# A change to a kernel

A Trainium2 kernel in raw Bass. Each change is traced through the code before it is run; then its result is given, and at the end why.

## The inputs

From the reference program:

~~~python
kernel_name = 'mk_adaln_ffn_d2_seqx_r8_6ee376'
~~~

The reference program's inputs, by name, type and shape:

~~~text
x: float32 [32, 128, 128]
fside_BxS_0: float32 [32, 128]
cond_1024: float32 [32, 128]
L0_cond_coeffs: float32 [3, 3, 3]
L0_ffn_Wg: float32 [128, 8]
L0_ffn_bg: float32 [8]
L0_ffn_W1: float32 [8, 128, 256]
L0_ffn_b1: float32 [8, 256]
L0_ffn_W2: float32 [8, 256, 128]
L0_ffn_b2: float32 [8, 128]
L1_cond_Wx: float32 [128, 128]
L1_cond_Wh: float32 [128, 128]
L1_cond_b: float32 [128]
L1_ffn_ln_scale: float32 [128]
L1_ffn_ln_bias: float32 [128]
L1_ffn_gate_w: float32 [8, 128]
L1_ffn_Wg: float32 [8, 128, 256]
L1_ffn_Wu: float32 [8, 128, 256]
L1_ffn_Wd: float32 [8, 256, 128]
L1_ffn_sWg: float32 [128, 256]
L1_ffn_sWu: float32 [128, 256]
L1_ffn_sWd: float32 [256, 128]
~~~

## The kernel

This version passes the check below. Parts that the changes do not touch are left out, as marked.

~~~python
from contextlib import ExitStack
import concourse.bass as bass
from concourse import mybir
ALU = mybir.AluOpType
ACT = mybir.ActivationFunctionType
F32 = mybir.dt.float32
F32R = mybir.dt.float32r
I32 = mybir.dt.int32
U32 = mybir.dt.uint32
AX_X = mybir.AxisListType.X
P = 128
B, T, D = 32, 128, 128
E, HID, TOPK = 8, 256, 2
NC = HID // P
STEPS = 16
BLK = STEPS * B
# ... lines 17 to 24 stand in the diff
ROW_GATE, ROW_LNS, ROW_LNB, ROW_CB, ROW_H0 = 0, 8, 9, 10, 32
SPLIT = 6
ALL_SLOTS, FULL_SLOTS = TOPK * TOK // P + E - 1, 40
assert FULL_SLOTS <= TOPK * SPLIT * BLK // P - (E - 1)
SLOTS = ALL_SLOTS, FULL_SLOTS, ALL_SLOTS - FULL_SLOTS
SHARED_SLOTS = NT
READ = 4
# ... lines 32 to 35 left out
ROW = D + 2
# ... lines 37 to 40 left out
STATE_RING, SILU_RING, ACT_RING = 4, 3, 4
CONSTS = {}
for _name, _size in (("ident", P), ("tri", P), ("ones", P), ("center", P), ("ramp", E), ("region", E), ("ids", GT * TOPK),
                     ("dest", max(LAYER_SLOTS)), ("full", TOK // P), ("upto", E * E), ("slot", max(WIDE)), ("power", NT), ("pad", ROW)):
    CONSTS[_name] = slice(sum(s.stop - s.start for s in CONSTS.values()),
                          sum(s.stop - s.start for s in CONSTS.values()) + _size)
# ... lines 47 to 56 left out
POST_AT = {"logits": 2, "one": 3, "two": 5, "gates": 8, "rows": 9, "ranks": 11, "blocks": 14, "slots": 16}
RANKS_ROW = POST_AT["ranks"] + AHEAD - SHARED_SLOTS
SCATTER_AT, PADS_AT = range(0, 2 * NT * TOPK), 32
# ... lines 60 to 63 left out
    return 2 * n
def step_col(s):
    return (s % 4) * P + (s // 4) * B
def ring_uses(place, size, count):
# ... lines 68 to 73 stand in the diff
    def __call__(self, ins):
        self.n += 1
        ins.then_inc(self.sem, 1)
        self.eng.wait_ge(self.sem, self.n)
def constant_tables():
    import numpy as np
    p, c = np.arange(P)[:, None], np.zeros((P, CONST_COLS), np.float32)
    c[:, CONSTS["ident"]] = np.eye(P)
    c[:, CONSTS["tri"]] = p < np.arange(P)
    c[:, CONSTS["ones"]] = 1.0
    c[:, CONSTS["center"]] = np.eye(P) - 1.0 / D
    c[:, CONSTS["ramp"]] = E - np.arange(E)
    c[:, CONSTS["region"]] = REGION * np.arange(E)
    t, k = np.divmod(np.arange(GT * TOPK), TOPK)
    c[:, CONSTS["ids"]] = t // NT * BLK + p * NT + t % NT + k * TOK
    c[:, CONSTS["dest"]] = TOPK * TOK + P * np.arange(max(LAYER_SLOTS)) + p
    c[:, CONSTS["full"]] = P * np.arange(TOK // P)
    c[:, CONSTS["upto"]] = np.tril(np.ones((E, E))).reshape(-1)
# ... lines 92 to 95 left out
def build(nc, consts, x, fside_BxS_0, cond_1024, L0_cond_coeffs, L0_ffn_Wg, L0_ffn_bg, L0_ffn_W1, L0_ffn_b1,
# ... lines 97 to 100 left out
    with ExitStack() as ctx:
        def sb(name, shape, dt=F32):
            return ctx.enter_context(nc.sbuf_tensor(name, shape, dt))
# ... lines 104 to 109 left out
        def carve(buf, *shapes):
            at = 0
            for shape in shapes:
                size = 1
                for s in shape:
                    size *= s
                part, at = buf[:, at:at + size], at + size
                if len(shape) == 2:
                    part = part.rearrange("p (a b) -> p a b", a=shape[0])
                elif len(shape) == 4:
                    part = part.rearrange("p (a b c d) -> p a b c d", a=shape[0], b=shape[1], c=shape[2])
                yield part
        banks = ctx.enter_context(nc.psum_tensor("banks", [P, 8, BLK], F32))
        poly_ps = [banks[:, k, :] for k in (0, 1, 2, 3, 5)]
        turn_x_ps, bank_c, bank_b = banks[:, 6, :], banks[:, 4, :], banks[:, 7, :]
        param_ps, logit_ps = bank_b[:, 2 * P:3 * P], bank_b[:, P:2 * P]
# ... lines 126 to 138 left out
        wgate0, gate_b0 = sb("wgate0", [P, E]), sb("gate_b0", [P, E])
        gate_b1, wgate1, wgate1c = sb("gate_b1", [P, E]), sb("wgate1", [P, E]), sb("wgate1c", [P, E])
        prow, pcol, lnb_tile = sb("prow", [P, P]), sb("pcol", [P, P]), sb("lnb_tile", [P, P])
        const_sb = sb("const_sb", [P, CONST_COLS])
        const = {k: const_sb[:, s] for k, s in CONSTS.items()}
        ident = const["ident"]
        coef, xpow = sb("coef", [96, 9]), sb("xpow", [96, D])
        ypow, scond, delta = sb("ypow", [96, 2, T]), sb("scond", [96, 3, T]), sb("delta", [96, B])
        hT, base = sb("hT", [P, (NB + 1) * BLK]), sb("base", [P, NB, BLK])
        parts_buf = sb("parts", [P, NB * TOPK * BLK])
        parts = parts_buf.rearrange("p (n k t) -> p n k t", n=NB, k=TOPK)
        sfac_buf, xT, hrow0 = carve(parts_buf, (3, BLK), (2, BLK), (2, GT, TOPK, ROW))
        sfac = sfac_buf[0:96, :, :]
        stream = sb("stream", [P, 3 * BLK])
        x1T, zt, z = (stream[:, k * BLK:(k + 1) * BLK] for k in range(3))
        hrow1, silu_out, gated, work = carve(first_w, (3, NT, TOPK, ROW), (2, BLK), (2, BLK), (1, 3 * BLK))
# ... lines 155 to 157 left out
        state_hi, state_lo = sb("state_hi", [P, STATE_RING, P], F32R), sb("state_lo", [P, STATE_RING, P], F32R)
        rt = {k: sb("rt_" + k, [P, GT, E]) for k in ("logit", "score", "one1", "d2", "two", "mask", "rank", "pick0", "pick1")}
        rt.update({k: sb("rt_" + k, [P, GT, E + 1]) for k in ("d", "th", "num", "den", "e")})
        rs = {k: sb("rs_" + k, [P, GT]) for k in ("m1", "s1", "s2", "sum", "top", "den", "inv")}
        picks = rt["pick0"], rt["pick1"]
        unused = sb("unused", [P, 1])
# ... lines 164 to 172 stand in the diff
        over, used = sb("over", [P, E]), sb("used", [P, E + 1])
        counts, ends, blocks = sb("counts", [P, E]), sb("ends", [P, E]), sb("blocks", [P, E])
        tables = [sb(f"table{k}", [P, PADS_AT_COL[k] + E], I32) for k in range(3)]
        rows = [next(carve(buf, (ROWS_RING, ROW))) for buf in (hT[:, BLK:], wgu)]
        silu_row, act_row, act_col = (sb(name, [P, size, HID]) for name, size in (
            ("silu_row", SILU_RING), ("act_row", ACT_RING), ("act_col", ACT_RING)))
        y_row, = carve(stream, (OUT_RING, D))
        y_dest = sb("y_dest", [P, OUT_RING], U32)
        state0 = sb("state0", [P, STATE_RING, P])
# ... lines 182 to 188 left out
        (x_turned, x_copied, poly_ready, poly_taken, z_ready, z_turned, z_copied, logits_ready) = [
            sem(s) for s in ("x_turned", "x_copied", "poly_ready", "poly_taken", "z_ready", "z_turned", "z_copied", "logits_ready")]
        rank_ready, rank_taken = by_layer("rank_ready"), by_layer("rank_taken")
        d_ready, th_ready, chosen_ready, gates_ready, pos_ready = [
            by_layer(s) for s in ("d_ready", "th_ready", "chosen_ready", "gates_ready", "pos_ready")]
# ... lines 194 to 196 left out
        scattered = [[[sem(f"scattered{k}{q}{pick}") for pick in range(TOPK)] for q in range(2 + k)] for k in range(2)]
# ... lines 198 to 203 left out
            by_layer(s) for s in ("turned", "state_ready", "up_ready", "slot_act", "act_turned", "act_copied", "result_ready", "y_ready")]
        one_added, summed = sem("one_added"), sem("summed")
        rows_in = [sem(f"rows_in{s}") for s in range(ROWS_RING)]
# ... lines 207 to 212 stand in the diff
            return layer and {SPLIT - 1: 1, NB - 1: 2}.get(n)
        def table_values(eng, d, at, count, most):
            return nc.values_load_multi_w_load_instructions(
                tables[d][0:1, bass.ds(at, count)], engines=[eng.engine], min_val=0, max_val=most,
                skip_runtime_bounds_check_because="the vector engine clamped the table's values")[1]
        def shared(w, part, c):
            return w[:, part * HID + c * P:part * HID + (c + 1) * P]
        x_quarters = x.rearrange("b (n q r) d -> q b n (r d)", n=NB, q=4)
        y_quarters = out.rearrange("b (n q r) d -> q b n (r d)", n=NB, q=4)
        result_rows = [r[0:TOPK * TOK, :].rearrange("(k n p r) d -> n p k (r d)", k=TOPK, n=NB, r=NT) for r in results]
        block = ctx.enter_context(nc.Block())
        @block.sync
        def _(sp):
            def load_x(first, blocks):
                for q in range(4):
                    sp.dma_start(base[q * B:(q + 1) * B, first:first + blocks, :], x_quarters[q][:, first:first + blocks, :]).then_inc(
                        x_in[first], 16)
            def finish_regions(d):
                sp.wait_ge(ends_ready[d], 1)
                for row in table_values(sp, d, PADS_AT_COL[d], E, PAD_ROWS - P):
                    sp.dma_start(regions[min(d, 1)][bass.ds(row, P), :], const["pad"]).then_inc(pads_done[d], 16)
            def slot_rows(d, middle=lambda: None):
                layer, start = min(d, 1), SLOTS[1] if d == 2 else 0
                sp.wait_ge(table_ready[d], 1)
                for j in range(SLOTS[d]):
# ... lines 238 to 247 stand in the diff
                    if r >= ROWS_RING:
                        sp.wait_ge(y_ready[layer], layer * SHARED_SLOTS + r - ROWS_RING + 1)
                    s = r % ROWS_RING
# ... lines 251 to 253 left out
            def results_landed(layer, count):
                for s in range(OUT_RING):
                    sp.wait_ge(results_out[s], 16 * (earlier(layer, s, OUT_RING) + ring_uses(s, OUT_RING, count)))
            def load_parts(n):
                sp.dma_start(parts[:, n, :, :], result_rows[1][n]).then_inc(parts1_in[n], 16)
            def load_weights():
                sp.dma_start(w1.rearrange("p (e h) -> p e h", e=E), L0_ffn_W1.rearrange("e d h -> d e h")).then_inc(w1_in, 16)
                for c in range(NC):
                    sp.dma_start(w2.rearrange("p (e c d) -> p e c d", c=NC, d=D)[:, :, c, :],
# ... lines 263 to 284 left out
            sp.dma_start(gate_b0[:, :], L0_ffn_bg.rearrange("(o e) -> o e", o=1).partition_broadcast(P).squeeze(1)).then_inc(small_in, 16)
# ... lines 286 to 290 left out
            for layer, d in ((0, 0), (1, 2)):
                sp.dma_start(regions[layer][PAD_ROWS:PAD_ROWS + P, :], const["pad"]).then_inc(pads_done[d], 16)
# ... lines 293 to 296 left out
            with sp.Fori(1, NB) as n:
                sp.wait_ge(parts0_in, 16 * n)
                sp.dma_start(parts[:, bass.ds(n, 1), :, :].squeeze(1), result_rows[0][bass.ds(n, 1)].squeeze(0)).then_inc(parts0_in, 16)
# ... lines 300 to 311 left out
        def _(pool):
            pool.memset(prow[:, :], 0.0).then_inc(cleared, 1)
            def factor(n, c):
                if n:
                    pool.wait_ge(poly_ready, 3 * n - c)
                src = scond[:, c, n * STEPS:(n + 1) * STEPS].rearrange("p (q r) -> p r q", q=4)
                pool.tensor_tensor(
                    sfac[:, c, :].rearrange("p (r q b) -> p r q b", r=4, q=4),
                    src.unsqueeze(3).to_broadcast([96, 4, 4, B]),
                    delta[:, :].unsqueeze(1).unsqueeze(1).to_broadcast([96, 4, 4, B]),
# ... lines 322 to 338 stand in the diff
            def scatter1(m):
                n, i = divmod(m, NT * TOPK)
                if i == 0:
                    pool.wait_ge(b_free, b_use(n) + 1)
                    pool.wait_ge(pos_ready[1], n + 1)
                    pool.sem_inc(scatter_go, 1)
                if n < SPLIT:
                    pool.wait_ge(h_done, scatter_step(m) + 1)
                send(1, n, *divmod(i, TOPK))
            def inv_std(n):
                pool.wait_ge(var_ready, n + 1)
                pool.tensor_tensor(rstd[:, :], var[:, :], const["power"], ALU.pow).then_inc(rstd_ready, 1)
# ... lines 351 to 353 left out
            def send_result(layer, r):
                s = r % OUT_RING
                pool.wait_ge(y_ready[layer], layer * SHARED_SLOTS + r + 1)
# ... lines 357 to 363 stand in the diff
                scatter0(g)
            for r in range(LAYER_SLOTS[0]):
                send_result(0, r)
# ... lines 367 to 371 left out
            for i in range(1, NB):
# ... lines 373 to 375 left out
                while m < SPLIT * NT * TOPK and scatter_step(m) < STEPS * (i + 1) + VAR_STEP:
# ... lines 377 to 379 left out
            for r in range(LAYER_SLOTS[1]):
                if r in SCATTER_AT:
                    scatter1(SPLIT * NT * TOPK + SCATTER_AT.index(r))
                send_result(1, r)
        @block.scalar
        def _(act):
            for a in range(3):
                act.dma_start(ypow[a * B:(a + 1) * B, 0, :], cond_1024).then_inc(cond_in, 16)
            for a in range(3):
                act.dma_start(coef[a * B:(a + 1) * B, :],
                              L0_cond_coeffs[a].rearrange("b c -> (b c)").unsqueeze(0).to_broadcast([B, 9])).then_inc(cond_in, 16)
# ... lines 391 to 394 left out
            def copy_x(n):
                act.wait_ge(x_turned, n + 1)
                if n >= 2:
# ... lines 398 to 415 stand in the diff
                cols_e = slice(e * 2 * HID, (e + 1) * 2 * HID)
                nc.scalar.copy(wgu_hi[:, cols_e], wgu[:, cols_e]).then_inc(wgu_cast, 1)
            def copy_turned0(j):
# ... lines 419 to 421 left out
                nc.scalar.copy(state0[:, j % STATE_RING, :], turned_ps[:, j % 2, 0:P]).then_inc(state_ready[0], 1)
# ... lines 423 to 427 left out
            def copy_act(layer, j):
# ... lines 429 to 431 left out
                nc.scalar.copy(act_col[:, j % ACT_RING, :], act_turned_ps[:, j % 2, 0:HID]).then_inc(act_copied[layer], 1)
# ... lines 433 to 448 left out
            def copy_x1(n):
                act.wait_ge(x1_turned, n + 1)
                nc.scalar.copy(x1T, bank_c).then_inc(x1_copied, 1)
            def copy_rows(n, p, k):
                if k == 0:
                    act.wait_ge(b_ready, b_use(n) + 1)
                    if n >= 3:
                        for pick in range(TOPK):
                            act.wait_ge(scattered[1][n % 3][pick], 16 * NT * (n // 3))
                ins = nc.scalar.copy(hrow1[:, n % 3, :, k, 0:D], bank_b.rearrange("p (t d) -> p t d", t=NT))
                if k == TOPK - 1:
                    ins.then_inc(b_free, 1)
# ... lines 461 to 479 left out
            def round_turned(r):
# ... lines 481 to 485 left out
                nc.scalar.copy(state_hi[:, r % STATE_RING, :], turned_ps[:, r % 2, 0:P]).then_inc(high_ready, 1)
# ... lines 487 to 491 left out
            def slots1():
                last, lag, count = NB - 1, ACT_LAG[1], SHARED_SLOTS + LAYER_SLOTS[1]
                for k in range(TOPK):
# ... lines 495 to 502 left out
                    if q == POST_AT["two"]:
                        router_tanh(1, last)
                for q in range(count - lag, count):
# ... lines 506 to 519 stand in the diff
                for n in nexts:
# ... lines 521 to 528 stand in the diff
            load_tables(ACT.Silu)
            copy_x1(0)
            for i in range(NB):
                stream_body(i, i % 2)
# ... lines 533 to 538 left out
        def _(dve):
            link = Chain(dve, dve_chain)
            def per_tile(v, n):
                return v[:, 0:n].unsqueeze(2).to_broadcast([P, n, E])
            def per_expert(v, n):
                return v[:, :].unsqueeze(1).to_broadcast([P, n, E])
            def factor(n, c):
                dve.wait_ge(poly_ready, 3 * n - c)
                src = scond[:, c, n * STEPS:(n + 1) * STEPS].rearrange("p (q r) -> p r q", q=4)
                dve.tensor_tensor(
                    sfac[:, c, :].rearrange("p (r q b) -> p r q b", r=4, q=4),
                    src.unsqueeze(3).to_broadcast([96, 4, 4, B]),
                    delta[:, :].unsqueeze(1).unsqueeze(1).to_broadcast([96, 4, 4, B]),
                    ALU.mult).then_inc(sfac_ready, 1)
            def factors(n):
                for c in (2, 1, 0):
                    factor(n, c)
            def condition(n):
                xb = xT[:, n % 2, :]
                dve.wait_ge(x_copied, n + 1)
                p2, p1, p0 = (poly_ps[(3 * n + k) % len(poly_ps)] for k in range(3))
                dve.wait_ge(poly_ready, 3 * n + 1)
                dve.tensor_tensor(zt, p2, xb, ALU.mult).then_inc(poly_taken, 1)
                dve.wait_ge(poly_ready, 3 * n + 2)
                dve.wait_ge(poly_taken, 2 * n + 1)
                dve.tensor_tensor(zt, p1, zt, ALU.add).then_inc(poly_taken, 1)
                dve.wait_ge(poly_taken, 2 * n + 2)
                link(dve.tensor_tensor(zt, zt, xb, ALU.mult))
                dve.wait_ge(poly_ready, 3 * n + 3)
                if n:
                    dve.wait_ge(logits_ready, n)
# ... lines 570 to 578 stand in the diff
                    ins = dve.bn_stats(stats[:, t, :], hrow1[:, n % 3, t, 0, 0:D])
                link(ins)
                for t in range(NT):
                    ins = dve.bn_aggr(moments[:, t, :], stats[:, t, :])
                link(ins)
                dve.tensor_scalar(var[:, :], moments[:, :, 1:2].squeeze(2), LN_EPS, None, ALU.add).then_inc(var_ready, 1)
            def logits1(n):
                use = b_use(n) + 1
                dve.wait_ge(b_ready, use + 1)
                dve.wait_ge(rstd_ready, n + 1)
                logit = rt["logit"][:, 0:NT, :]
                dve.tensor_tensor(logit, bank_b[:, 0:NT * E].rearrange("p (t e) -> p t e", e=E),
                                  per_tile(rstd, NT), ALU.mult).then_inc(b_free, 1)
# ... lines 592 to 598 stand in the diff
                link(dve.tensor_tensor(d, logit, per_tile(rs["m1"], tiles), ALU.subtract))
                link(dve.scalar_tensor_tensor(out=score, in0=d, scalar=0.0, in1=per_expert(const["ramp"], tiles), op0=ALU.is_ge, op1=ALU.mult))
                link(dve.tensor_reduce(rs["s1"][:, 0:tiles], score, AX_X, ALU.max))
                link(dve.tensor_tensor(one1, score, per_tile(rs["s1"], tiles), ALU.is_equal))
                link(dve.scalar_tensor_tensor(out=d2, in0=one1, scalar=NEG, in1=d, op0=ALU.mult, op1=ALU.add))
# ... lines 604 to 610 stand in the diff
                link(dve.tensor_reduce(rs["s2"][:, 0:tiles], score, AX_X, ALU.max))
                link(dve.tensor_tensor(two, score, per_tile(rs["s2"], tiles), ALU.is_equal))
                mask = rt["mask"]
                if layer == 0:
                    dve.tensor_tensor(mask[:, 0:tiles, :], one1, two, ALU.add).then_inc(chosen_ready[0], 1)
                else:
                    link(dve.tensor_tensor(mask[:, 0:tiles, :], one1, two, ALU.add))
                    now, after = before[n % 2], before[1 - n % 2]
                    for t in range(NT - 1):
                        link(dve.tensor_tensor(now[:, t + 1, :], now[:, t, :], mask[:, t, :], ALU.add))
                    dve.tensor_tensor(after[:, 0, :], now[:, NT - 1, :], mask[:, NT - 1, :], ALU.add).then_inc(chosen_ready[1], 1)
                    dve.wait_ge(chosen_ready[1], n + 1)
            def choose(layer, n):
# ... lines 624 to 630 stand in the diff
                link(dve.tensor_scalar(den, th, -1.0, 1.0, ALU.mult, ALU.add))
                dve.reciprocal(den, den)
                link(dve.tensor_scalar(num, th, 1.0, None, ALU.add))
                link(dve.tensor_tensor(e, num, den, ALU.mult))
                dve.tensor_scalar(rs["top"][:, 0:tiles], e2, 1.0, None, ALU.add)
                link(dve.tensor_reduce(rs["sum"][:, 0:tiles], rt["e"][:, 0:tiles, 0:E], AX_X, ALU.add))
                link(dve.scalar_tensor_tensor(out=rs["den"][:, 0:tiles], in0=rs["sum"][:, 0:tiles], scalar=(EPS0, EPS1)[layer],
# ... lines 638 to 659 stand in the diff
                                  per_expert(const["region"], tiles), ALU.add).then_inc(rank_taken[layer], 1)
                d = counted_after(layer, n)
                if d:
                    dve.tensor_scalar(counts[:, :], count_ps[d], 1.0 - P if d == 1 else 0.0, None, ALU.add).then_inc(count_taken, 1)
                    dve.wait_ge(count_taken, d)
                if layer == 0:
                    link(dve.tensor_reduce(new_choices[:, :], rt["mask"][:, 0:tiles, :].rearrange("p t e -> p e t"), AX_X, ALU.add))
                dve.wait_ge(rank_taken[layer], n + 1)
                for k, chosen in enumerate(("one1", "two")):
                    ins = dve.tensor_tensor(picks[k][:, 0:tiles, :], rank, rt[chosen][:, 0:tiles, :], ALU.mult)
                link(ins)
                if layer == 0 and n < NG - 1:
                    dve.tensor_tensor(choices[:, :], choices[:, :], new_choices[:, :], ALU.add)
# ... lines 673 to 679 stand in the diff
                    link(dve.tensor_copy(counts[:, :], count_ps[0]))
                link(dve.tensor_tensor(ends[:, :], counts[:, :], const["region"], ALU.add))
                dve.tensor_copy(tables[d][:, PADS_AT_COL[d]:], ends[:, :]).then_inc(ends_ready[d], 1)
                dve.wait_ge(ends_ready[d], 1)
            def find_blocks(d):
                by_full = [P, E, TOK // P]
                filled, upto_v, _, _ = temporaries(d)
                link(dve.tensor_tensor(filled[:, :, :], counts[:, :].unsqueeze(2).to_broadcast(by_full),
                                       const["full"].unsqueeze(1).to_broadcast(by_full), ALU.is_gt))
                link(dve.tensor_reduce(blocks[:, :], filled[:, :, :], AX_X, ALU.add))
                if d == 2:
                    link(dve.tensor_tensor(blocks[:, :], blocks[:, :], used[:, 0:E], ALU.subtract))
                link(dve.tensor_tensor(upto_v[:, :, :], blocks[:, :].unsqueeze(1).to_broadcast([P, E, E]),
                                       const["upto"].rearrange("p (a b) -> p a b", a=E), ALU.mult))
                link(dve.tensor_reduce(ends[:, :], upto_v[:, :, :], AX_X, ALU.add))
                if d == 1:
                    link(dve.tensor_scalar(over[:, :], ends[:, :], -float(FULL_SLOTS), 0.0, ALU.add, ALU.max))
                    link(dve.tensor_tensor(used[:, 0:E], blocks[:, :], over[:, :], ALU.subtract))
                    link(dve.tensor_scalar(used[:, 0:E], used[:, 0:E], 0.0, None, ALU.max))
                if d == 2:
                    link(dve.tensor_tensor(blocks[:, :], blocks[:, :], used[:, 0:E], ALU.add))
                    link(dve.tensor_tensor(blocks[:, :], blocks[:, :], used[:, 1:E + 1], ALU.subtract))
            def make_table(d):
                by_slot = [P, WIDE[d], E]
                _, _, passed, per_slot = temporaries(d)
# ... lines 705 to 725 left out
            def gate_result(layer, r, e=None):
# ... lines 727 to 736 left out
                dve.tensor_scalar(y, result, gate, None, ALU.mult).then_inc(y_ready[layer], 1)
# ... lines 738 to 757 left out
            def multiply(n, c):
# ... lines 759 to 763 left out
                dve.tensor_tensor(gated[:, c, :], silu_out[:, c, :], pair_ps[:, 1, :], ALU.mult).then_inc(prod_done, 1)
# ... lines 765 to 796 left out
            def multiply_slot(q):
# ... lines 798 to 800 left out
                dve.tensor_tensor(act_row[:, q % ACT_RING, :], silu_row[:, q % SILU_RING, :], up_ps[:, q % 2, HID:2 * HID],
                                  ALU.mult).then_inc(slot_act[1], 1)
            def add_shared_slot(q):
                dve.wait_ge(result_ready[1], q + 1)
                tile = base[:, NB - 1, q * P:(q + 1) * P]
                dve.tensor_tensor(tile, result_ps[:, q % 2, 0:D], tile, ALU.add).then_inc(y_ready[1], 1)
# ... lines 807 to 846 left out
            dve.memset(choices[:, :], 0.0)
# ... lines 848 to 850 left out
            link(dve.tensor_tensor(ypow[:, 1, :], ypow[:, 0, :], ypow[:, 0, :], ALU.mult))
            dve.tensor_tensor(xpow[64:96, :], xpow[64:96, :], xpow[64:96, :], ALU.mult)
            for c in range(3):
                link(dve.tensor_scalar(scond[:, c, :], ypow[:, 0, :], coef[:, 3 + c:4 + c], coef[:, c:c + 1], ALU.mult, ALU.add))
            for c in range(3):
                link(dve.scalar_tensor_tensor(out=scond[:, c, :], in0=ypow[:, 1, :], scalar=coef[:, 6 + c:7 + c],
                                              in1=scond[:, c, :], op0=ALU.mult, op1=ALU.add))
            dve.wait_ge(consts_in, 16)
            for g in range(3):
# ... lines 860 to 886 stand in the diff
            dve.wait_ge(gate1_ready, 1)
            dve.tensor_copy(gate_b1[:, :], gate1_ps[:, 0:E])
            dve.tensor_copy(wgate1c[:, :], gate1_ps[:, E:2 * E]).then_inc(gate1_taken, 1)
            for e in range(E):
                dve.wait_ge(wgu_cast, e + 1)
                cols_e = slice(e * 2 * HID, (e + 1) * 2 * HID)
# ... lines 893 to 903 left out
        def _(pe):
            def mm(dst, w, v, start=True, stop=True, **kw):
                return nc.tensor.matmul(dst, w, v, start=start, stop=stop, **kw)
            def turn(bank, tiles, ready):
                for t, tile in enumerate(tiles):
                    ins = nc.tensor.transpose(bank[:, t * P:(t + 1) * P], tile, ident)
                ins.then_inc(ready, 1)
            def turn_x(n):
                pe.wait_ge(x_in[load_of(n)], 4 * 16)
                if n:
                    pe.wait_ge(x_copied, n)
                turn(turn_x_ps, [base[:, n, t * P:(t + 1) * P] for t in range(NT)], x_turned)
            def polynomial(n):
                for c in (2, 1, 0):
                    pe.wait_ge(sfac_ready, 3 * n + 3 - c)
                    k = 3 * n + 2 - c
                    if k >= len(poly_ps):
                        last, power = divmod(k - len(poly_ps), 3)
                        pe.wait_ge(*((z_ready, last + 1) if power == 2 else (poly_taken, 2 * last + power + 1)))
                    mm(poly_ps[k % len(poly_ps)], xpow[:, :], sfac[:, c, :]).then_inc(poly_ready, 1)
            def rows_and_logits(n):
                pe.wait_ge(z_ready, n + 1)
# ... lines 926 to 948 stand in the diff
                pe.wait_ge(chosen_ready[1], n + 1)
                if n < NB - 1:
                    pe.wait_ge(rank_taken[1], n)
                    pe.wait_ge(x1_copied, min(n + 2 if n < SPLIT - 1 else n + 3, NB))
                if n == SPLIT:
                    pe.wait_ge(count_taken, 1)
                mm(dst, const["tri"], rt["mask"][:, 0:NT, :].rearrange("p t e -> p (t e)"), stop=False, skip_group_check=True)
                if d:
                    mm(count_ps[d], const["ones"], before[1 - n % 2][:, 0, :], start=False, skip_group_check=True)
# ... lines 958 to 964 stand in the diff
                s = r % ROWS_RING
                pe.wait_ge(rows_in[s], 16 * (earlier(layer, s, ROWS_RING) + r // ROWS_RING + 1))
                if r >= 2:
# ... lines 968 to 973 left out
                nc.tensor.transpose(turned_ps[:, r % 2, 0:P], rows[layer][:, s, 0:D], ident).then_inc(turned[layer], 1)
            def hidden_slot(j, e):
# ... lines 976 to 978 left out
                mm(up_ps[:, j % 2, 0:HID], state0[:, j % STATE_RING, :], w1[:, bass.ds(e * HID, HID)]).then_inc(up_ready[0], 1)
            def gate_and_up(q, e):
# ... lines 981 to 985 left out
                mm(up_ps[:, q % 2, :], state_hi[:, s, :], wgu_hi[:, expert], stop=False)
                mm(up_ps[:, q % 2, :], state_hi[:, s, :], wgu_lo[:, expert], start=False, stop=False)
                mm(up_ps[:, q % 2, :], state_lo[:, s, :], wgu_hi[:, expert], start=False).then_inc(up_ready[1], 1)
            def shared_gate_and_up(q):
# ... lines 990 to 993 left out
                mm(up_ps[:, q % 2, :], hT[:, hcols(NB - 1, q * P, P)], sw_raw[:, 0:2 * HID]).then_inc(up_ready[1], 1)
# ... lines 995 to 1001 left out
            def slot_down(layer, j, w, at):
# ... lines 1003 to 1007 left out
                for c in range(NC):
                    ins = mm(result_ps[:, j % 2, 0:D], act_col[:, j % ACT_RING, c * P:(c + 1) * P],
                             w[:, bass.ds(at + c * P, P)], start=(c == 0), stop=(c == NC - 1))
                ins.then_inc(result_ready[layer], 1)
# ... lines 1012 to 1071 left out
            def rnn_step(n, p, s):
                pe.wait_ge(h_done, STEPS * n + s + 1)
                prev = hT[:, hcols(n, step_col(s - 1), B)] if s else hT[:, hcols(n - 1, step_col(STEPS - 1), B)]
                mm(rnn_ps[:, p, step_col(s):step_col(s) + B], wh[:, :], prev, start=False, stop=True,
                   skip_group_check=True).then_inc(rnn_ready, 1)
# ... lines 1077 to 1081 left out
            def logits1(n, tiles):
                if tiles[0] == 0:
                    pe.wait_ge(b_free, b_use(n) + 1)
                for t in tiles:
                    ins = mm(bank_b[:, t * E:(t + 1) * E], hT[:, hcols(n, t * P, P)], wgate1c[:, :])
                if tiles[-1] == NT - 1:
                    ins.then_inc(b_ready, 1)
            def pair(n, c, part, k):
                w = NC * n + c
                if k == 0 and w:
                    pe.wait_ge((silu_done, prod_done)[part], w)
                off = k * BLK // 2
                ins = mm(pair_ps[:, part, off:off + BLK // 2], shared(sw_raw, part, c), hT[:, hcols(n, off, BLK // 2)])
                if k:
                    ins.then_inc(pair_ready, 1)
            def down1(n, p, c, tiles):
# ... lines 1098 to 1101 left out
                for t in tiles:
                    tile = slice(t * P, (t + 1) * P)
                    ins = mm(acc[:, p, tile], gated[:, c, tile], shared(sw_raw, 2, c), start=(c == 0 and t == 0),
                             stop=(c == NC - 1), skip_group_check=True)
                if tiles[-1] == NT - 1:
                    ins.then_inc(down1_done, 1)
# ... lines 1108 to 1111 left out
            def stream_body(i, p):
                post, ahead = i > 0, i + 1 < NB
                for s in range(STEPS):
# ... lines 1115 to 1119 left out
                    if 2 <= i <= SPLIT and s == RANKS_AT:
                        ranks1(i - 2)
                    if post:
                        for c in range(NC):
                            for part in range(2):
                                if s in PAIR_AT[c][part]:
                                    pair(i - 1, c, part, PAIR_AT[c][part].index(s))
                        if s in LOGIT1_AT:
                            k = LOGIT1_AT.index(s)
# ... lines 1129 to 1133 left out
                    if ahead:
                        if s == TURN_X1_AT:
                            turn_back(i + 1)
                        if s in XP_AT:
                            rnn_input(i + 1, 1 - p, XP_AT.index(s))
                    if i >= SPLIT and s == LAST_RANKS_AT:
                        ranks1(i - 1)
            pe.wait_ge(consts_in, 16)
# ... lines 1142 to 1165 stand in the diff
            mm(gate1_ps[:, E:2 * E], const["center"], wgate1[:, :]).then_inc(gate1_ready, 1)
            pe.wait_ge(rank_taken[0], NG)
            pe.wait_ge(table_ready[0], 1)
            pe.wait_ge(w1_in, 16)
# ... lines 1170 to 1172 left out
            for _ in range(GAP_FILL[0]):
# ... lines 1174 to 1179 left out
            for s in range(OUT_RING):
                pe.wait_ge(results_out[s], 16 * ring_uses(s, OUT_RING, SLOTS[0]))
            for _ in range(GAP_FILL[1]):
# ... lines 1183 to 1207 left out
~~~

## The check

Each version is built for the chip and then run in the instruction-level simulator with its race detector on. The run must end, and the outputs must be finite and agree with the reference within bounds. A version can fail by a data race, a semaphore race, a deadlock, NaN or inf, wrong values, a read of memory that it has not written, or a refusal by the build. The simulator fills memory that was never written with NaN and refuses most reads of bytes that still belong to an earlier tile. The race detector takes semaphore waits and drains, with what follows from them, as order. Queue order serves between TensorE's matmuls and transposes, except in the row-tile case below; on another engine it does not order a compute instruction's write after an earlier compute instruction's read, whatever the distance. It also counts as data races, when nothing orders them, two engines on one PSUM bank and 32-partition quadrant, reads included; two matmuls from different row tiles of one tiling mode into one bank and quadrant; and two Pool instructions in which different Q7 cores both read or both write the same 16 partitions, the cores being counted from each operand's start partition. A wait on an engine's compute instruction covers its earlier compute instructions. Most reads of SBUF or PSUM bytes last written under another tensor's name are refused, padding included.

## Change 1, to the kernel above

~~~diff
--- before.py
+++ after.py
@@ -17,8 +17,10 @@
 TOK = T * B
 NB = TOK // BLK
 NT = BLK // P
-GROUP = 2
-NG, GT = NB // GROUP, GROUP * NT
+GROUPS = (0,), (1, 2), (3, 4), (5, 6), (7,)
+NG, GT = len(GROUPS), max(len(g) for g in GROUPS) * NT
+EARLY = 2
+WARM = 4, 5
 TEMP = 5.0
 EPS0, EPS1, LN_EPS = 1e-9, 1e-5, 1e-5
 NEG = -3.0e38
@@ -68,6 +70,12 @@
     return (count - place + size - 1) // size
 def earlier(layer, place, size):
     return ring_uses(place, size, LAYER_SLOTS[0]) if layer else 0
+def group_of(n):
+    return next((g, blocks.index(n)) for g, blocks in enumerate(GROUPS) if n in blocks)
+def tiles_of(layer, n):
+    return NT if layer else len(GROUPS[n]) * NT
+def tiles_on(layer, q, n):
+    return sum(tiles_of(layer, m) for m in range(n) if m % (2 + layer) == q)
 class Chain:
     def __init__(self, eng, sem):
         self.eng, self.sem, self.n = eng, sem, 0
@@ -164,9 +172,8 @@
         stats, moments = sb("stats", [P, NT, 6]), sb("moments", [P, NT, 2])
         var, rstd = sb("var", [P, NT]), sb("rstd", [P, NT])
         hrows = [hrow0, hrow1]
-        tiles_of = GT, NT
-        ids = [sb(f"ids{k}", [P, tiles_of[k], TOPK]) for k in range(2)]
-        poss = [[sb(f"pos{k}{q}", [P, tiles_of[k], TOPK], U32) for q in range(2 + k)] for k in range(2)]
+        ids = [sb(f"ids{k}", [P, (GT, NT)[k], TOPK]) for k in range(2)]
+        poss = [[sb(f"pos{k}{q}", [P, (GT, NT)[k], TOPK], U32) for q in range(2 + k)] for k in range(2)]
         pos_f = sb("pos_f", [P, GT, TOPK])
         choices, new_choices = sb("choices", [P, E]), sb("new_choices", [P, E])
         before = [sb(f"before{q}", [P, NT, E]) for q in range(2)]
@@ -207,6 +214,8 @@
         results_out = [sem(f"results_out{s}") for s in range(OUT_RING)]
         parts1_in = [sem(f"parts1_in{n}") for n in range(NB)]
         dve_chain, scatter_go = sem("dve_chain"), sem("scatter_go")
+        def next_blocks(g):
+            return GROUPS[g + 1] if g + 1 < NG else ()
         def hcols(n, off=0, size=BLK):
             return bass.ds((n + 1) * BLK + off, size)
         def counted_after(layer, n):
@@ -238,10 +247,10 @@
                     if j % READ == 0:
                         first_rows = table_values(sp, d, ROWS_AT_COL[d] + j, READ, PAD_ROWS)
                     if j == 0:
-                        blocks_sent = SPLIT if d == 1 else NB
+                        sent_until = (NG, SPLIT, NB)[d]
                         for q, sent in enumerate(scattered[layer]):
                             for pick in range(TOPK):
-                                sp.wait_ge(sent[pick], 16 * NT * ring_uses(q, 2 + layer, blocks_sent))
+                                sp.wait_ge(sent[pick], 16 * tiles_on(layer, q, sent_until))
                         if d != 1:
                             sp.wait_ge(pads_done[d], 16 * (E + 1))
                     r = start + j
@@ -322,17 +331,18 @@
                     ALU.mult).then_inc(sfac_ready, 1)
             def send(layer, n, t, k):
                 ring = 2 + layer
-                q, sent = n % ring, tiles_of[layer] * (n // ring) + t
+                q = n % ring
+                sent = tiles_on(layer, q, n) + t
                 if t:
                     pool.wait_ge(scattered[layer][q][k], 16 * sent)
                 pool.indirect_dma_start(regions[layer], bass.IndirectOffsetOnAxis(ap=poss[layer][q][:, t, k:k + 1], axis=0),
                                         hrows[layer][:, q, t, k, :], None).then_inc(scattered[layer][q][k], 16)
             def scatter0(g):
-                pool.wait_ge(z_copied, GROUP * (g + 1))
+                pool.wait_ge(z_copied, GROUPS[g][-1] + 1)
                 pool.wait_ge(pos_ready[0], g + 1)
                 pool.sem_inc(scatter_go, 1)
-                for t in range(GT):
-                    if t == GT - 1 and g == NG - 1:
+                for t in range(tiles_of(0, g)):
+                    if t == tiles_of(0, g) - 1 and g == NG - 1:
                         pool.sem_inc(nearly_sent, 1)
                     for k in range(TOPK):
                         send(0, g, t, k)
@@ -357,7 +367,7 @@
                 pool.indirect_dma_start(results[layer], bass.IndirectOffsetOnAxis(ap=y_dest[:, s:s + 1], axis=0),
                                         y_row[:, s, :], None).then_inc(results_out[s], 16)
             pool.wait_ge(scond_ready, 1)
-            for n in range(GROUP):
+            for n in range(EARLY):
                 for c in (2, 1, 0):
                     factor(n, c)
             for g in range(NG):
@@ -398,18 +408,18 @@
                     act.wait_ge(z_ready, n - 1)
                 nc.scalar.copy(xT[:, n % 2, :], turn_x_ps).then_inc(x_copied, 1)
             def copy_z(n):
-                g, half = divmod(n, GROUP)
+                g, part = group_of(n)
                 act.wait_ge(z_turned, n + 1)
-                if g >= 2 and half == 0:
+                if g >= 2 and part == 0:
                     for pick in range(TOPK):
-                        act.wait_ge(scattered[0][g % 2][pick], 16 * GT * (g // 2))
+                        act.wait_ge(scattered[0][g % 2][pick], 16 * tiles_on(0, g % 2, g))
                 src = bank_c.rearrange("p (t d) -> p t d", t=NT)
                 for k in range(TOPK):
-                    ins = nc.scalar.copy(hrow0[:, g % 2, half * NT:(half + 1) * NT, k, 0:D], src)
+                    ins = nc.scalar.copy(hrow0[:, g % 2, part * NT:(part + 1) * NT, k, 0:D], src)
                 ins.then_inc(z_copied, 1)
             def router_tanh(layer, n):
                 act.wait_ge(d_ready[layer], n + 1)
-                part = slice(0, tiles_of[layer])
+                part = slice(0, tiles_of(layer, n))
                 nc.scalar.activation(rt["th"][:, part, :], rt["d"][:, part, :], ACT.Tanh,
                                      scale=0.5 / (TEMP if layer == 0 else 1.0)).then_inc(th_ready[layer], 1)
             def cast_wgu(e):
@@ -506,14 +516,15 @@
                     copy_act(1, q)
             act.wait_ge(params_turned, 1)
             nc.scalar.copy(pcol[:, :], param_ps[:, 0:P]).then_inc(pcol_copied, 1)
-            copy_x(0)
-            copy_x(1)
-            copy_z(0)
-            copy_z(1)
+            for n in range(EARLY):
+                copy_x(n)
+            for n in GROUPS[0]:
+                copy_z(n)
             for g in range(NG):
-                nexts = range(GROUP * (g + 1), min(GROUP * (g + 2), NB))
+                nexts = next_blocks(g)
                 for n in nexts[:1]:
-                    copy_x(n)
+                    if n >= EARLY:
+                        copy_x(n)
                 router_tanh(0, g)
                 for n in nexts[1:]:
                     copy_x(n)
@@ -521,8 +532,8 @@
                     copy_z(n)
                 if g == 1:
                     act.wait_ge(wgu_in, 32)
-                if g >= NG // 2:
-                    for e in range(E // 2 * (g - NG // 2), E // 2 * (g - NG // 2 + 1)):
+                if g >= NG - 2:
+                    for e in range(E // 2 * (g - NG + 2), E // 2 * (g - NG + 3)):
                         cast_wgu(e)
             load_tables(ACT.Gelu)
             slots0()
@@ -570,9 +581,10 @@
                 dve.tensor_tensor(z, p0, zt, ALU.add).then_inc(z_ready, 1)
                 dve.wait_ge(z_ready, n + 1)
             def logits0(g):
-                dve.wait_ge(logits_ready, GROUP * (g + 1))
-                link(dve.tensor_tensor(rt["logit"][:, :, :], logit_ps[:, 0:GT * E].rearrange("p (t e) -> p t e", e=E),
-                                       per_expert(gate_b0, GT), ALU.add))
+                dve.wait_ge(logits_ready, GROUPS[g][-1] + 1)
+                tiles = tiles_of(0, g)
+                link(dve.tensor_tensor(rt["logit"][:, 0:tiles, :], logit_ps[:, 0:tiles * E].rearrange("p (t e) -> p t e", e=E),
+                                       per_expert(gate_b0, tiles), ALU.add))
             def variance1(n, p):
                 dve.wait_ge(b_free, b_use(n) + 1)
                 for t in range(NT):
@@ -592,7 +604,7 @@
                 dve.wait_ge(b_free, use + 1)
                 link(dve.tensor_tensor(logit, logit, per_expert(gate_b1, NT), ALU.add))
             def choose_one(layer, n):
-                tiles = tiles_of[layer]
+                tiles = tiles_of(layer, n)
                 logit, score, one1, d2 = (rt[k][:, 0:tiles, :] for k in ("logit", "score", "one1", "d2"))
                 d, m2 = rt["d"][:, 0:tiles, 0:E], rt["d"][:, 0:tiles, E:E + 1].squeeze(2)
                 link(dve.tensor_reduce(rs["m1"][:, 0:tiles], logit, AX_X, ALU.max))
@@ -604,7 +616,7 @@
                 dve.tensor_reduce(m2, d2, AX_X, ALU.max).then_inc(d_ready[layer], 1)
                 dve.wait_ge(d_ready[layer], n + 1)
             def choose_two(layer, n):
-                tiles = tiles_of[layer]
+                tiles = tiles_of(layer, n)
                 score, one1, d2, two = (rt[k][:, 0:tiles, :] for k in ("score", "one1", "d2", "two"))
                 link(dve.tensor_tensor(score, d2, rt["d"][:, 0:tiles, E:E + 1].to_broadcast([P, tiles, E]), ALU.is_equal))
                 link(dve.tensor_tensor(score, score, per_expert(const["ramp"], tiles), ALU.mult))
@@ -624,7 +636,7 @@
                 choose_one(layer, n)
                 choose_two(layer, n)
             def gate_values(layer, n):
-                tiles = tiles_of[layer]
+                tiles = tiles_of(layer, n)
                 th, num, den, e = (rt[k][:, 0:tiles, :] for k in ("th", "num", "den", "e"))
                 e2 = rt["e"][:, 0:tiles, E:E + 1].squeeze(2)
                 dve.wait_ge(th_ready[layer], n + 1)
@@ -638,22 +650,22 @@
                                               in1=rs["top"][:, 0:tiles], op0=ALU.mult, op1=ALU.add))
                 link(dve.reciprocal(rs["inv"][:, 0:tiles], rs["den"][:, 0:tiles]))
             def gate_rows(layer, n, q):
-                tiles = tiles_of[layer]
+                tiles = tiles_of(layer, n)
                 e2, hrow = rt["e"][:, 0:tiles, E:E + 1].squeeze(2), hrows[layer][:, q, :, :, :]
                 ring = 2 + layer
                 if n >= ring:
                     for pick in range(TOPK):
-                        dve.wait_ge(scattered[layer][q][pick], 16 * tiles * (n // ring))
-                dve.tensor_copy(hrow[:, :, 0, D:D + 1].squeeze(2), rs["inv"][:, 0:tiles])
-                dve.tensor_tensor(hrow[:, :, 1, D:D + 1].squeeze(2), e2, rs["inv"][:, 0:tiles], ALU.mult)
-                link(dve.tensor_copy(hrow[:, :, :, D + 1:D + 2].squeeze(3), ids[layer][:, :, :]))
+                        dve.wait_ge(scattered[layer][q][pick], 16 * tiles_on(layer, q, n))
+                dve.tensor_copy(hrow[:, 0:tiles, 0, D:D + 1].squeeze(2), rs["inv"][:, 0:tiles])
+                dve.tensor_tensor(hrow[:, 0:tiles, 1, D:D + 1].squeeze(2), e2, rs["inv"][:, 0:tiles], ALU.mult)
+                link(dve.tensor_copy(hrow[:, 0:tiles, :, D + 1:D + 2].squeeze(3), ids[layer][:, 0:tiles, :]))
                 dve.tensor_scalar(ids[layer][:, :, :], ids[layer][:, :, :], float(tiles * P), None, ALU.add).then_inc(gates_ready[layer], 1)
                 dve.wait_ge(gates_ready[layer], n + 1)
             def gates(layer, n, q):
                 gate_values(layer, n)
                 gate_rows(layer, n, q)
             def positions(layer, n, q):
-                tiles = tiles_of[layer]
+                tiles = tiles_of(layer, n)
                 rank = rt["rank"][:, 0:tiles, :]
                 dve.wait_ge(rank_ready[layer], n + 1)
                 dve.tensor_tensor(rank, rank_ps(layer, n)[:, 0:tiles * E].rearrange("p (t e) -> p t e", e=E),
@@ -673,7 +685,7 @@
                 for k in range(TOPK):
                     ins = dve.tensor_reduce(pos_f[:, 0:tiles, k:k + 1].squeeze(2), picks[k][:, 0:tiles, :], AX_X, ALU.add)
                 link(ins)
-                dve.tensor_copy(poss[layer][q][:, :, :], pos_f[:, 0:tiles, :]).then_inc(pos_ready[layer], 1)
+                dve.tensor_copy(poss[layer][q][:, 0:tiles, :], pos_f[:, 0:tiles, :]).then_inc(pos_ready[layer], 1)
             def find_ends(d):
                 if d == 0:
                     dve.wait_ge(counted, 1)
@@ -860,27 +872,29 @@
                 ins = dve.tensor_copy(delta[32 * g:32 * g + 32, :], const_sb[32 * g:32 * g + 32, 32 * g:32 * g + 32])
             ins.then_inc(scond_ready, 1)
             for layer in range(2):
-                size = tiles_of[layer] * TOPK
+                size = (GT, NT)[layer] * TOPK
                 dve.tensor_copy(ids[layer][:, :, :].rearrange("p t k -> p (t k)"), const["ids"][:, 0:size])
             dve.wait_ge(pcol_copied, 1)
             dve.tensor_copy(hT[:, step_col(STEPS - 1):step_col(STEPS - 1) + B], pcol[:, ROW_H0:ROW_H0 + B]).then_inc(h_done, 1)
             dve.tensor_scalar(wgate1[:, :], pcol[:, ROW_GATE:ROW_GATE + E], pcol[:, ROW_LNS:ROW_LNS + 1], None, ALU.mult)
             dve.tensor_scalar(lnb_tile[:, :], const["ones"], pcol[:, ROW_LNB:ROW_LNB + 1], None, ALU.mult).then_inc(pcol_ready, 1)
-            for n in range(GROUP):
+            for n in range(EARLY):
                 condition(n)
             dve.wait_ge(small_in, 2 * 16)
             for g in range(NG):
-                nexts = range(GROUP * (g + 1), min(GROUP * (g + 2), NB))
+                nexts = next_blocks(g)
                 for n in nexts[:1]:
-                    factors(n)
+                    if n >= EARLY:
+                        factors(n)
                 logits0(g)
                 choose(0, g)
+                gates(0, g, g % 2)
+                positions(0, g, g % 2)
                 for n in nexts[1:]:
                     factors(n)
-                gates(0, g, g % 2)
-                positions(0, g, g % 2)
                 for n in nexts:
-                    condition(n)
+                    if n >= EARLY:
+                        condition(n)
             find_ends(0)
             find_blocks(0)
             make_table(0)
@@ -926,23 +940,25 @@
                 if n:
                     pe.wait_ge(z_copied, n)
                 turn(bank_c, [z[:, t * P:(t + 1) * P] for t in range(NT)], z_turned)
-                if n and n % GROUP == 0:
-                    pe.wait_ge(d_ready[0], n // GROUP)
+                g, part = group_of(n)
+                if g and part == 0:
+                    pe.wait_ge(d_ready[0], g)
                 for t in range(NT):
-                    at = (n % GROUP * NT + t) * E
+                    at = (part * NT + t) * E
                     ins = mm(logit_ps[:, at:at + E], z[:, t * P:(t + 1) * P], wgate0[:, :])
                 ins.then_inc(logits_ready, 1)
             def ranks0(g):
-                dst = bank_b[:, 0:GT * E]
-                mask = rt["mask"][:, :, :].rearrange("p t e -> p (t e)")
+                tiles = tiles_of(0, g)
+                dst = bank_b[:, 0:tiles * E]
+                mask = rt["mask"][:, 0:tiles, :].rearrange("p t e -> p (t e)")
                 pe.wait_ge(chosen_ready[0], g + 1)
                 if g:
                     pe.wait_ge(rank_taken[0], g)
                 mm(dst, const["tri"], mask, stop=False, skip_group_check=True)
-                mm(dst.rearrange("p (t e) -> p t e", e=E), const["ones"], choices[:, :].unsqueeze(1).to_broadcast([P, GT, E]),
+                mm(dst.rearrange("p (t e) -> p t e", e=E), const["ones"], choices[:, :].unsqueeze(1).to_broadcast([P, tiles, E]),
                    start=False, stop=False, skip_group_check=True)
-                for t in range(1, GT):
-                    ins = mm(dst[:, t * E:], const["ones"], mask[:, 0:(GT - t) * E], start=False, stop=(t == GT - 1), skip_group_check=True)
+                for t in range(1, tiles):
+                    ins = mm(dst[:, t * E:], const["ones"], mask[:, 0:(tiles - t) * E], start=False, stop=(t == tiles - 1), skip_group_check=True)
                 ins.then_inc(rank_ready[0], 1)
             def ranks1(n):
                 dst, d = rank_ps(1, n)[:, 0:NT * E], counted_after(1, n)
@@ -958,7 +974,7 @@
                 mm(dst, const["ones"], before[n % 2][:, :, :].rearrange("p t e -> p (t e)"),
                    start=False, skip_group_check=True).then_inc(rank_ready[1], 1)
             def count0():
-                for t in range(GT):
+                for t in range(tiles_of(0, NG - 1)):
                     mm(count_ps[0], const["ones"], rt["mask"][:, t, :], start=(t == 0), stop=False, skip_group_check=True)
                 mm(count_ps[0], const["ones"], choices[:, :], start=False, skip_group_check=True).then_inc(counted, 1)
             def turn_rows(layer, r):
@@ -1142,24 +1158,33 @@
             turn_x(0)
             pe.wait_ge(params_in, 5 * 16)
             nc.tensor.transpose(param_ps[:, 0:P], prow[:, :], ident).then_inc(params_turned, 1)
+            for _ in range(WARM[0]):
+                mm(poly_ps[-1][:, 0:P], ident, ident)
             turn_x(1)
-            polynomial(0)
-            polynomial(1)
+            for _ in range(WARM[1]):
+                mm(poly_ps[-1][:, 0:P], ident, ident)
+            for n in range(EARLY):
+                polynomial(n)
             pe.wait_ge(pcol_copied, 1)
             pe.wait_ge(small_in, 2 * 16)
-            rows_and_logits(0)
-            rows_and_logits(1)
+            for n in GROUPS[0]:
+                rows_and_logits(n)
             for g in range(NG):
-                nexts = range(GROUP * (g + 1), min(GROUP * (g + 2), NB))
+                nexts = next_blocks(g)
                 for n in nexts[:1]:
-                    turn_x(n)
-                    polynomial(n)
+                    if n >= EARLY:
+                        turn_x(n)
+                        polynomial(n)
                 ranks0(g)
+                for n in nexts:
+                    if n < EARLY:
+                        rows_and_logits(n)
                 for n in nexts[1:]:
                     turn_x(n)
                     polynomial(n)
                 for n in nexts:
-                    rows_and_logits(n)
+                    if n >= EARLY:
+                        rows_and_logits(n)
             count0()
             pe.wait_ge(pcol_ready, 1)
             mm(gate1_ps[:, 0:E], lnb_tile[:, :], pcol[:, ROW_GATE:ROW_GATE + E])
~~~

### Trace

**Step 1. The diff, hunk by hunk.**
- Constants: `GROUP`, `NG`, `GT` become `GROUPS = (0,), (1, 2), (3, 4), (5, 6), (7,)`, NG 5, GT 8; `EARLY = 2` and `WARM = 4, 5` are new.
- Helpers: `group_of`, `tiles_of(layer, n)`, `tiles_on(layer, q, n)` are added.
- `ids`, `poss`: shapes keep 8 tiles for layer 0 and 4 for layer 1. `next_blocks` is new.
- sync: the waits on `scattered` use `tiles_on`.
- pool: `send`, `scatter0` and the early `factor` loop change.
- scalar: `copy_z`, `router_tanh`, the start and group loop, and the trip of `cast_wgu` change.
- vector: `logits0`, `choose_*`, `gate_*` and `positions` use per-group tiles. The group loop now runs `gates` and `positions` before `factors(nexts[1:])`, and skips block 1.
- tensor: `rows_and_logits`, `ranks0` and `count0` change. Warm matmuls go into `poly_ps[-1]`. The group loop issues `rows_and_logits(1)` after `ranks0(0)`.

**Step 2. Group sizes and ids.** NB = 8, NT = 4, BLK = 512. The tile counts are 4, 8, 8, 8, 4, which sum to 32 = TOK / P. The `ids` advance by `float(tiles * P)`: 512, 1024, 1024, 1024, so the groups start at tokens 0, 512, 1536, 2560, 3584. These are blocks 0, 1, 3, 5, 7. The table gives `t // NT * BLK + p * NT + t % NT`, so slot t = 4 of group 1 is block 2. The ids are right.

**Step 3. Scatter counts.** Layer 0, q = 0 holds groups 0, 2, 4: 4 + 8 + 4 = 16 tiles. q = 1 holds groups 1 and 3: 16 tiles. For g = 2, `copy_z` waits for 16 * `tiles_on(0, 0, 2)` = 64, which is the 4 tiles of group 0. For g = 4 it waits for 16 * 12 = 192. `send` waits for 16 * (previous tiles + t), the exact count so far on that semaphore. The sync wait at d = 0 uses `tiles_on(0, q, 5)` = 16 tiles, 256. In layer 1, d = 1 has sent_until 6, two blocks per q, 8 tiles, equal to `NT * ring_uses(q, 3, 6)`. The counts agree.

**Step 4. Casts.** `g >= NG - 2` gives g = 3 with e 0..3 and g = 4 with e 4..7. All eight experts are cast once, after the wait on `wgu_in` at g = 1. This closes.

**Step 5. Warm matmuls.** `poly_ps[-1]` is bank 5, columns 0..127. The first real user is k = 4 in `polynomial(1)`, a start=True matmul on the same engine, and the vector engine reads it only after `poly_ready`. `ident` sits behind `pe.wait_ge(consts_in, 16)`. TensorE matmuls start and complete in program order, so these writes are harmless.

**Step 6. Could the start deadlock?** Vector runs condition(0), then condition(1), which waits `logits_ready` >= 1. PE reaches `rows_and_logits(0)` after both polynomials; k = 5 in polynomial(1) needs `poly_taken` >= 1, from condition(0). `rows_and_logits(0)` needs `z_ready` >= 1, and since g = 0 there is no `d_ready` wait. So condition(1) proceeds and `z_ready` reaches 2. Vector then runs logits0(0) (`logits_ready` >= 1) and choose, and PE runs ranks0(0). Scalar has done copy_x(0), copy_x(1), copy_z(0), then router_tanh(0,0), which feeds `gates`. Scalar next waits in copy_x(2) for `x_turned` 3, which PE gives after rows_and_logits(1). PE's turn there needs `z_copied` >= 1, already issued. No cycle appears.

**Step 7. What guards bank 7 around `rows_and_logits(1)`?** `bank_b = banks[:, 7, :]` and `logit_ps = bank_b[:, P:2 * P]`. `ranks0(0)` writes `dst = bank_b[:, 0:tiles * E]` in the same bank, and `positions(0, 0)` reads those ranks with `dve.tensor_tensor(rank, rank_ps(layer, n)...)`, incrementing `rank_taken[0]`. The body of `rank_ps` is left out, but the values it must read for layer 0 are those that ranks0 puts in bank_b.
PE's order at g = 0 is: ranks0(0), its last matmul increments `rank_ready[0]` to 1; then, since 1 < EARLY, `rows_and_logits(1)`. Its waits are:
- `z_ready` >= 2: met by condition(1), which precedes logits0(0) on vector.
- `z_copied` >= 1: met by copy_z(0) on scalar, which waits only for `z_turned` 1.
- `d_ready[0]` >= 1 (g = 1, part 0): met in choose_one(0, 0), before `positions`.
Then four matmuls write `logit_ps[:, at:at + E]` in bank 7, all 128 partitions.
Vector meanwhile waits `rank_ready[0]` >= 1 and reads bank 7. Both actions follow the last rank matmul, and no wait puts either before the other.

**Step 8. Does another line order them?** The only PE wait on `rank_taken[0]` is in `ranks0`, `if g: pe.wait_ge(rank_taken[0], g)`, which first acts in ranks0(1), after the logits of block 1. The other direction fails too: `positions(0, 0)` waits for no `logits_ready` above 1, and `gates` waits only on `th_ready`, whose scalar instruction needs `d_ready` 1. The columns differ (0..31 against 128..159), but the Trainium skill's PSUM page states that a TensorE write and a VectorE read collide per bank and quadrant, disjoint columns included.

**Step 9. Was this pair ordered before?** Before the change, rows_and_logits(2) was the first after ranks0(0). It needed `z_ready` 3, from condition(2), which follows positions(0, 0) on vector and waits through its own completions. Block 1's logits preceded ranks0(0). The move removed that cover for block 1 alone. For g = 1, rows_and_logits(3) needs `z_ready` 4 from condition(3), after positions(0, 1), so later groups stay ordered.

**Step 10. Remaining places.** `count0` uses `tiles_of(0, 4)` = 4, and `choices` holds groups 0..3 through `n < NG - 1`. ranks0 loops t = 1..3 or 1..7, with widths matching `(tiles - t) * E`. The `hrow` slices are bounded to `0:tiles`. z itself is safe: condition(2) waits `logits_ready` 2. The values look right.

**Step 11. Weighing.** The arithmetic of uneven groups holds and no deadlock shows. The pair in bank 7, block 1's logit matmuls against the vector read of group 0's ranks, is unordered on every schedule. A race detector that counts PSUM bank sharing should report it early in layer 0, before any output is compared.

Verdict before the run: it fails with a data race (chance of passing: 6 in 100).

### Result

The version failed with a data race.

~~~text
PsumBankConflict: PSUM bank conflict (core 0): DVE READ(banks) and the earlier PE WRITE(banks) both use PSUM bank 7, partitions 0-31, and nothing orders them: the earlier instruction is PE instruction #45 and engine DVE is only synchronized with PE instructions through #37.
Prior Instruction I-8488 :  PE Matmult out=[dt.float32@banks_set+3736:[[4096, 128], [1, 8]]] in=[dt.float32@wgate0_set:[[8, 128], [1, 8]], dt.float32@stream_set+1408:[[1536, 128], [1, 128]]] start_tensor_calc=True stop_tensor_calc=True tile_size=(128, 128) tile_position=(0, 0)  update:S[logits_ready]++1
Current Instruction I-4502 : DVE TensorTensor wait:S[rank_ready0]>=1 out=[dt.float32@rt_rank_set:[[64, 128], [1, 32]]] in=[dt.float32@banks_set+3584:[[4096, 128], [1, 32]], dt.float32@const_sb_set+520:[[917, 128], [0, 4], [1, 8]]] op=AluOpType.add  update:S[rank_taken0]++1
~~~

## Trying a fix

Step 7 found this: PE #45 is a logit matmul of block 1 at bank 7, offset 3736, while I-4502 reads group 0's ranks at 3584. Synchronization reaches only PE #37. The repair needs `rank_taken[0]` before the logits; `rows_and_logits` serves every group there.

~~~diff
--- before.py
+++ after.py
@@ -944,4 +944,5 @@
                 if g and part == 0:
                     pe.wait_ge(d_ready[0], g)
+                    pe.wait_ge(rank_taken[0], g)
                 for t in range(NT):
                     at = (part * NT + t) * E
~~~

The logits of block 1 now follow the rank read. `positions(0, 0)` needs `ranks0(0)`, already issued, and `router_tanh(0, 0)`, which needs only `d_ready`, so no cycle forms. Later groups already satisfy the wait through `z_ready`. No space or count changes. The remaining risk is a second fault hidden by this early stop, perhaps in left-out lines, but the printed waits around `sfac`, `z` and the scatters hold. Chance of passing: 89 in 100.

The patched version passed the check.

The run confirms that `pe.wait_ge(rank_taken[0], g)` orders the pair and that no deadlock follows; the patched version was not run on a chip. It cures the fault. Given up is any overlap of block 1's logit matmuls, and of the PE work queued behind them, with `gates(0, 0)` and with `positions(0, 0)` up to its rank read, which increments `rank_taken[0]`. The kept `d_ready[0]` wait is now implied, since `choose_one(0, g - 1)` precedes `positions(0, g - 1)` on the vector engine.

## Why change 1 failed

The deciding rule is in the Trainium skill's PSUM page and in the check: two engines on one bank and quadrant need an order, even on disjoint columns. In the kernel before change 1, block 1's logits preceded `ranks0(0)`, so the vector engine's wait on `rank_ready[0]` covered them, and block 2's needed `z_ready` 3, which comes after `positions(0, 0)`.

On a chip, an overlap in time raises `PSUM_COLLISION` and can return wrong rank values; whether the two overlap there is not run.

The trace in hindsight. Steps 7 and 8 decided it. One detail in step 8 is false: "The only PE wait on `rank_taken[0]` is in `ranks0`". PE also has `pe.wait_ge(rank_taken[0], NG)`, after the group loop, which is too late to order this pair. Step 7 inferred the read's bank because the body of `rank_ps` is left out; the message's operand confirms it. The run of the patched version settles that the uneven groups, the scatter counts and the warm matmuls, taken together, pass the check in the simulator.

To carry over. When a PE block is moved across the matmul that signals a vector read, check, whenever both use the same PSUM bank and quadrant, even on disjoint columns, that some wait orders its writes after that read or the read after its writes.
